# A change to a kernel

A Trainium2 kernel in raw Bass. Each change is traced through the code before it is run; then its result is given, and at the end why.

## The inputs

The reference program's inputs, by name, type and shape:

~~~text
x: float32 [3125, 64]
src: int32 [53125]
dst: int32 [53125]
edge_attr_16: float32 [53125, 16]
L0_gnn_W1: float32 [64, 64]
L0_gnn_b1: float32 [64]
L0_gnn_W2: float32 [64, 64]
L0_gnn_b2: float32 [64]
L0_gnn_gamma: float32 [64]
L0_gnn_beta: float32 [64]
L1_gnn_W1: float32 [64, 256]
L1_gnn_b1: float32 [256]
L1_gnn_W2: float32 [256, 256]
L1_gnn_b2: float32 [256]
L1_gnn_W3: float32 [256, 64]
L1_gnn_b3: float32 [64]
L2_gnn_enc_W: float32 [64, 64]
L2_gnn_enc_b: float32 [64]
L2_gnn_msg_W1: float32 [3, 144, 64]
L2_gnn_msg_b1: float32 [3, 64]
L2_gnn_msg_W2: float32 [3, 64, 64]
L2_gnn_msg_b2: float32 [3, 64]
L2_gnn_gru_Wih: float32 [3, 64, 192]
L2_gnn_gru_Whh: float32 [3, 64, 192]
L2_gnn_gru_bih: float32 [3, 192]
L2_gnn_gru_bhh: float32 [3, 192]
L2_gnn_ro_W1: float32 [64, 64]
L2_gnn_ro_b1: float32 [64]
L2_gnn_ro_W2: float32 [64, 64]
L2_gnn_ro_b2: float32 [64]
L3_gnn_W1: float32 [64, 64]
L3_gnn_a_src1: float32 [64]
L3_gnn_a_dst1: float32 [64]
L3_gnn_b1: float32 [64]
L3_gnn_W2: float32 [64, 64]
L3_gnn_a_src2: float32 [64]
L3_gnn_a_dst2: float32 [64]
L3_gnn_b2: float32 [64]
~~~

## The kernel

This version passes the check below. Parts that the changes do not touch are left out, as marked.

~~~python
from contextlib import ExitStack
import concourse.bass as bass
from concourse import mybir
F32 = mybir.dt.float32
I32 = mybir.dt.int32
U32 = mybir.dt.uint32
I16 = mybir.dt.int16
U8 = mybir.dt.uint8
BF16 = mybir.dt.bfloat16
F16 = mybir.dt.float16
F8 = mybir.dt.float8e5
ALU = mybir.AluOpType
ACT = mybir.ActivationFunctionType
AX = mybir.AxisListType
P = 128
N, E, D = 3125, 53125, 64
NT = -(-N // P)
NP = NT * P
COLS, GROUPS = 8, 4
SPAN = COLS * GROUPS
L = -(-E // P)
L = -(-L // SPAN) * SPAN
EP = P * L
NG = L // COLS
TRIPS = L // SPAN
# ... lines 26 to 32 left out
NC = -(-NP // CH)
# ... lines 34 to 38 left out
ZERO_W = L * D // NG
# ... lines 40 to 126 left out
class Hot:
    def __init__(self, hot):
        self.hot, self.u = hot, sum(hot)
        self.first = next(j for j in range(GROUPS) if hot[j])
# ... lines 131 to 144 left out
class Pass:
    def __init__(self, k, most, near, last, width=D):
        self.k, self.most, self.near, self.last, self.width = k, most, near, last, width
    def unit(self, i):
        return self.last if i == TRIPS - 1 else self.near if i == TRIPS - 2 else self.most
# ... lines 150 to 161 left out
CHUNKS_BEFORE = [sum(w.before(TRIPS) for w in PASSES[:k]) for k in range(len(PASSES) + 1)]
# ... lines 163 to 172 left out
EIGHTH = L * EF // 8
# ... lines 174 to 178 left out
def units_of(x):
    return (TRIPS + 1 - x) // 2
# ... lines 181 to 184 left out
def cols(c):
    return slice(c * CH, min(NP, (c + 1) * CH))
class Chain:
    def __init__(self, eng, sem):
        self.eng, self.sem, self.n = eng, sem, 0
    def link(self, ins):
        ins.then_inc(self.sem, 1)
        self.n += 1
        self.eng.wait_ge(self.sem, self.n)
# ... lines 194 to 197 left out
def build(nc, a, out):
    with ExitStack() as ctx:
        ctx.enter_context(nc.allow_non_contiguous_dma(reason="a few columns of one value per partition"))
        def sb(name, shape, dt=F32):
            return ctx.enter_context(nc.sbuf_tensor(name, shape, dt))
        def sem(name):
            return ctx.enter_context(nc.semaphore(name))
        def dram(name, shape, dt=F32):
            return nc.dram_tensor(name, shape, dt, kind="Internal").ap()
        tab = [dram(f"tab{k}", (NP, WG if k >= 5 else D)) for k in range(7)]
        qtab = [dram(f"qtab{l}", (NP, D)) for l in range(NLAYER)]
        adtab = [dram(f"adtab{l}", (NP, 2)) for l in range(2)]
        q_at_start = dram("q_at_start", (EP, D))
        ad_at_start = dram("ad_at_start", (EP, 2))
        sums = dram("sums", (EP + 1, D))
        sums_w = dram("sums_w", (EP + 1, WG))
        first_d = dram("first_d", (NP + 1, 1))
        kept = [dram(f"kept{q}", (TRIPS * P, len(TILES[q]) * UMAX * P // 2), I16) for q in range(len(TILES))]
        ef_mix = dram("ef_mix", (len(COMBOS) * EF, L * P), BF16)
        codes = dram("codes", (EACH + NPL, TRIPS * UMAX * P), U8)
        big = sb("big", [P, 8 * NP])
        PLACE = {0: 0, 2: 1, 3: 2, 4: 3, 5: 4, 7: 5, 6: 6, 1: 7}
        FM = [big[:, PLACE[k] * NP:(PLACE[k] + 1) * NP] for k in range(8)]
        spans = sb("spans", [P, NP])
        src_i = sb("src_i", [P, L], I32)
        dst_f = sb("dst_f", [P, L + 1])
        same = sb("same", [P, L])
        pen = sb("pen", [P, L])
        running_max = sb("running_max", [P, L + 1])
        ad_e = sb("ad_e", [P, L, 2])
        xN = sb("xN", [P, NT, D])
        nodes = sb("nodes", [P, NT * (W + WG)])
        yN = nodes[:, 0:NT * W].rearrange("p (t d) -> p t d", t=NT)
        gN = nodes[:, NT * W:].rearrange("p (t d) -> p t d", t=NT)
        ringG = sb("ringG", [P, RING, COLS * WG])
        cold_max = max(unit.cold(j) for way in PASSES[2:5] for unit in (way.most, way.near, way.last) for j in range(GROUPS))
        edge_side = sb("edge_side", [P, QRING * COLS * D + ERING * cold_max * P // 2])
        ringQ = edge_side[:, 0:QRING * COLS * D].rearrange("p (s n) -> p s n", s=QRING)
        ringE = edge_side[:, QRING * COLS * D:][:, 0:ERING * cold_max * P // 2].bitcast(BF16).rearrange(
            "p (s n) -> p s n", s=ERING)
        staged = TRIPS * UMAX
        pair_words = UMAX * P // 4
        hot_stage = big[:, 0:EACH * staged].bitcast(I32).rearrange("p (x n) -> p x n", x=EACH)
        stage = [big[:, m * EACH * staged:(m + 1) * EACH * staged].rearrange("p (x n) -> p x n", x=EACH)
                 for m in range(1, 6 + NPL)]
        codes_made = edge_side[:, 0:(EACH + NPL) * staged // 4].bitcast(U8).rearrange("p (x n) -> p x n", x=EACH + NPL)
        low = nodes[:, 0:EACH * pair_words].bitcast(U8).rearrange("p (x n) -> p x n", x=EACH)
        match = nodes[:, EACH * pair_words:2 * EACH * pair_words]
        dst_parts = nodes[:, 2 * EACH * pair_words:2 * EACH * pair_words + L + 1].bitcast(BF16).rearrange("p (x n) -> p x n", x=2)
        sets_end = 2 * NT * pair_words
        planes = big[:, sets_end:sets_end + NPL * pair_words].bitcast(U32).rearrange("p (x n) -> p x n", x=NPL)
        twins = sb("twins", [P, EACH, TRIPS, UMAX], I32)
        zero_row = sb("zero_row", [P, WG])
        opener = sb("opener", [P, 2 * 4 * D], F16)
        q_row = sb("q_row", [P, NLAYER, D])
        ad_row = sb("ad_row", [P, 2, 2])
        ident = sb("ident", [P, P])
        ones = sb("ones", [P, 1])
        node_i = sb("node_i", [P, NT], I32)
        node_f = sb("node_f", [P, NT])
# ... lines 258 to 264 stand in the diff
        deg = sb("deg", [P, NT])
        tmp = sb("tmp", [P, NT])
        top = sb("top", [P, NT])
        gap3 = sb("gap3", [P, NT, 3])
        start_i = sb("start_i", [P, NT], I32)
        end_i = sb("end_i", [P, NT], I32)
        dst_first = sb("dst_first", [P, 1], I32)
        tail = sb("tail", [P, 2])
        tail_i = sb("tail_i", [P, 2], I32)
        row_i = sb("row_i", [P, 1], I32)
        beside_i = sb("beside_i", [P, 2], I32)
        beside = sb("beside", [P, 2])
        below = sb("below", [P, 2])
        flag = sb("flag", [P, 6])
        stat = sb("stat", [P, NT])
        rstd = sb("rstd", [P, NT])
        eps = sb("eps", [P, 1])
        adN = sb("adN", [P, NT, 2])
        three = sb("three", [P, NT, 3])
        top_beside = sb("top_beside", [P, NT])
        pair = sb("pair", [P, 2, 2, COLS])
        expo = sb("expo", [P, 2, 2, COLS])
        alpha = sb("alpha", [P, COLS])
        tails = sb("tails", [P, W + 2])
        tail_max = sb("tail_max", [P, 2])
        last_of = sb("last_of", [P, 1])
        pen_row = sb("pen_row", [1, P + 1])
        last_row = sb("last_row", [1, P])
        val_row = sb("val_row", [1, P])
        car_row = sb("car_row", [1, 2, P])
        bn = sb("bn", [D, 8])
        bn_chunk = sb("bn_chunk", [D, NC, 6])
# ... lines 297 to 313 left out
        w_n = sb("w_n", [P, NLAYER, P])
        b_z, b_r = sb("b_z", [P, NLAYER, 2]), sb("b_r", [P, NLAYER, 2])
        b_n = sb("b_n", [P, NLAYER, 2])
        ro1, ro2, c_ro = sb("ro1", [P, W]), sb("ro2", [W, D]), sb("c_ro", [W, 1])
        ew_pq = sb("ew_pq", [D, 2 * D])
        gw = sb("gw", [D, 2, D])
        gwx = sb("gwx", [D, 2, WX])
        g_a = sb("g_a", [D, 2, 3])
        g_b0, g_b1 = sb("g_b0", [D, 1]), sb("g_b1", [P, D])
        def split_of(way):
            at, n = 5 * NP, 4 * way.width
            return big[:, at:at + NT * n // 2].bitcast(F16).rearrange("p (t j) -> p t j", t=NT)
        def tiles_of(s, ts):
            return big[:, (s * NT + ts.start) * pair_words:(s * NT + ts.stop) * pair_words]
        def hot_of(i):
            return [tiles_of(i % 2, range(t, t + 1)).bitcast(F8) for t in range(NT)]
        def parts_of(way):
            size = UMAX * 4 * way.width
            at = 5 * NP + NT * 2 * way.width
            home = big[:, at:at + size] if way.k else edge_side[:, 0:size]
            return home.rearrange("p (u n) -> p u n", u=UMAX)
        def bank_of(k, i, m):
            return m + CHUNKS * (i % 2) if k < 2 else m
        ef_raw = [edge_side[:, n * EIGHTH:(n + 1) * EIGHTH] for n in range(2)]
        ef_parts = ringE.rearrange("p s n -> p (s n)")[:, 0:3 * EIGHTH].rearrange("p (k n) -> p k n", k=3)
        zeros = gN.rearrange("p t d -> p (t d)")[:, 0:2 * L]
        dst_i = gN.rearrange("p t d -> p (t d)")[:, 2 * L:3 * L - 14].bitcast(I32)
        dst_tail = ad_e[:].rearrange("p l o -> p (l o)")[:, 0:14].bitcast(I32)
        ps = ctx.enter_context(nc.psum_tensor("ps", [P, 8, 512], F32))
        src_in, edges_in, x_in, weights_in = sem("src_in"), sem("edges_in"), sem("x_in"), sem("weights_in")
        hot_src_in, codes_ready, codes_out = sem("hot_src_in"), sem("codes_ready"), sem("codes_out")
        codes_in = [sem(f"codes_in{q}") for q in range(len(TILES))]
# ... lines 346 to 352 stand in the diff
        filled, done_a, done_v = sem("filled"), sem("done_a"), sem("done_v")
        vchain = sem("vchain")
        split_ready = sem("split_ready")
        hot_ready = sem("hot_ready")
        hot_kept, hot_fed = ([[sem(f"{name}{q}_{x}") for x in range(2)] for q in range(len(TILES))]
                             for name in ("hot_kept", "hot_fed"))
        ef_raw_in, ef_split, ef_mix_out = [sem(f"ef_raw_in{n}") for n in range(2)], sem("ef_split"), sem("ef_mix_out")
        w_e_split, w_e_in = sem("w_e_split"), sem("w_e_in")
        chunk_done, evicted, placed = sem("chunk_done"), sem("evicted"), sem("placed")
        unit_open = sem("unit_open")
        gathered = [sem(f"gathered{s}") for s in range(RING)]
        slot_open = [sem(f"slot_open{s}") for s in range(RING)]
        q_in = [sem(f"q_in{s}") for s in range(QRING)]
        ef_in = [sem(f"ef_in{s}") for s in range(ERING)]
        edge_product, q_filled = sem("edge_product"), sem("q_filled")
        edge_summed, clipped = sem("edge_summed"), sem("clipped")
        summed = sem("summed")
        gap_ready, weighted = sem("gap_ready"), sem("weighted")
        sums_in = [sem(f"sums_in{c}") for c in range(NC)]
        table_out, qtable_out = sem("table_out"), sem("qtable_out")
        q_scattered, q_row_in = sem("q_scattered"), sem("q_row_in")
        adtab_out, ad_scattered = sem("adtab_out"), sem("ad_scattered")
        ad_row_in, ad_in = sem("ad_row_in"), sem("ad_in")
        maxima_ready, maxima_turned = sem("maxima_ready"), sem("maxima_turned")
        carries_ready, carries_turned = sem("carries_ready"), sem("carries_turned")
        tail_gap, tail_scale, tails_ready = sem("tail_gap"), sem("tail_scale"), sem("tails_ready")
        bn_scale_ready, bn_done = sem("bn_scale_ready"), sem("bn_done")
        spread_ready, spread_done = sem("spread_ready"), sem("spread_done")
        prep_filled, prep_drained, prep_read = sem("prep_filled"), sem("prep_drained"), sem("prep_read")
        deg_ready, carried, node_weighted, normed = sem("deg_ready"), sem("carried"), sem("node_weighted"), sem("normed")
        out_done = sem("out_done")
        OPEN = 8
        def done(name, c):
            return (done_a if WHO[name] == "A" else done_v), DONE_AT[name, c]
        src_d, dst_d, x_d, ef_d = a["src"], a["dst"], a["x"], a["edge_attr_16"]
        FILL = lambda name, c: (filled, FILLED_AT[name, c])
        STATE = FM[1][D:P]
        pq = FM[6].rearrange("p (t d) -> p t d", t=NT)
# ... lines 391 to 396 stand in the diff
        def chunk(x, c, width=D):
            return x[:, tiles(c).start:tiles(c).stop, 0:width]
        def rows_of(k, g):
            return ringG[:, slot_of(k, g), 0:COLS * PASSES[k].width]
        def last_row_of(k):
            w = PASSES[k].width
            return rows_of(k, NG - 1)[:, (COLS - 1) * w:]
        def last_row_wide(k):
            return ringG[:, slot_of(k, NG - 1), (COLS - 1) * D:COLS * D + 1]
        ef_raw_d = ef_d.rearrange("f (h x) -> (f h) x", h=8)
        def ef_mix_d(k):
            return ef_mix[k * EF:(k + 1) * EF].rearrange("f (h x) -> (f h) x", h=8)
        sums_g = sums[0:EP].rearrange("(p l) d -> p (l d)", p=P)
        sums_wg = sums_w[0:EP].rearrange("(p l) d -> p (l d)", p=P)
        q_g = q_at_start.rearrange("(p l) d -> p (l d)", p=P)
        ad_g = ad_at_start.rearrange("(p l) d -> p (l d)", p=P)
        wih, whh = (a[f"L2_gnn_gru_W{n}"].rearrange("l k n -> k l n") for n in ("ih", "hh"))
        bih, bhh = (a[f"L2_gnn_gru_b{n}"].rearrange("l (g d) -> d l g", g=3) for n in ("ih", "hh"))
        weight_loads = [
            (w01[:], a["L0_gnn_W1"]), (w02[:], a["L0_gnn_W2"]),
            (c0[:, 0:1], a["L0_gnn_b1"].unsqueeze(1)), (c0[:, 1:2], a["L0_gnn_b2"].unsqueeze(1)),
            (c0[:, 2:3], a["L0_gnn_gamma"].unsqueeze(1)), (c0[:, 3:4], a["L0_gnn_beta"].unsqueeze(1)),
            (w11[:], a["L1_gnn_W1"]), (w12[:], a["L1_gnn_W2"].rearrange("(k p) n -> p k n", p=P)),
            (w13[:], a["L1_gnn_W3"].rearrange("(k p) n -> p k n", p=P)),
            (c1[:, 0:1], a["L1_gnn_b1"][0:P].unsqueeze(1)), (c1[:, 1:2], a["L1_gnn_b1"][P:HID].unsqueeze(1)),
            (c1[:, 2:3], a["L1_gnn_b2"][0:P].unsqueeze(1)), (c1[:, 3:4], a["L1_gnn_b2"][P:HID].unsqueeze(1)),
            (enc_w[:, D:P], a["L2_gnn_enc_W"]), (enc_b[D:P], a["L2_gnn_enc_b"].unsqueeze(1)),
            (w_pq[D:P, :, 0:D], a["L2_gnn_msg_W1"][:, 0:D, :].rearrange("l k n -> k l n")),
            (w_pq[D:P, :, D:2 * D], a["L2_gnn_msg_W1"][:, D:2 * D, :].rearrange("l k n -> k l n")),
            (w_m2[0:D], a["L2_gnn_msg_W2"].rearrange("l k n -> k l n")),
            (w_m2[D:W], a["L2_gnn_msg_b2"].unsqueeze(0)),
            (w_rz[0:D, :, 0:D], wih[:, :, D:2 * D]), (w_rz[0:D, :, D:P], wih[:, :, 0:D]),
# ... lines 429 to 456 left out
        def _(sp):
# ... lines 458 to 460 left out
            sp.dma_start(dst_i, dst_d[:, 0:L - 14]).then_inc(edges_in, 16)
            sp.dma_start(dst_tail, dst_d[:, L - 14:L]).then_inc(edges_in, 16)
            sp.dma_start(beside_i[1:P, 0:1], dst_d[0:P - 1, L - 1:L]).then_inc(edges_in, 16)
# ... lines 464 to 496 left out
            def trip(k, i, l=None):
                for j in range(GROUPS):
# ... lines 499 to 504 left out
                    if k and i + 2 < TRIPS:
                        feed_piece(k, i + 2, j)
                    store_sums(k, g)
                    if k == 0 and i + 2 < TRIPS:
                        keep_piece(i + 2, j)
                        if i + 3 < TRIPS:
                            load_codes(i + 3, j)
            def feed_piece(k, i, q):
                sp.wait_ge(chunk_done, CHUNKS_BEFORE[k] + PASSES[k].before(i - 1) if i >= 2 else
                           CHUNKS_BEFORE[k - 1] + PASSES[k - 1].before(TRIPS - 1 + i))
# ... lines 515 to 534 left out
            for i in range(FIRST_AT + 1, TRIPS):
# ... lines 536 to 542 left out
            for i in range(TRIPS):
# ... lines 544 to 548 left out
            for l in range(NLAYER):
# ... lines 550 to 566 left out
                for i in range(TRIPS):
                    trip(2 + l, i, l)
            for l in range(2):
# ... lines 570 to 584 left out
                for i in range(TRIPS):
# ... lines 586 to 590 left out
        def _(pool):
# ... lines 592 to 597 left out
            def scatter(table, index, in_ap):
                return pool.indirect_dma_start(out=table, out_offset=bass.IndirectOffsetOnAxis(ap=index, axis=0),
                                               in_=in_ap, in_offset=None, bounds_check=EP - 1, oob_is_err=False)
# ... lines 601 to 622 left out
            made(pool.memset(ident[:], 0.0), 1)
            made(pool.affine_select(out=ident[:], in_=ident[:], compare_op=ALU.not_equal, fill=1.0, base=0,
# ... lines 625 to 627 left out
            made(pool.iota(tail_i[:], pattern=[[1, 2]], base=L - 1, channel_multiplier=L), 5)
            made(pool.iota(row_i[:], pattern=[[1, 1]], base=0, channel_multiplier=1), 6)
            made(pool.iota(FM[1].bitcast(I32), pattern=[[1, NP]], base=0, channel_multiplier=0), 7)
# ... lines 631 to 658 left out
        def _(act):
# ... lines 660 to 696 left out
                    for x, m in enumerate(unit.chunks):
                        copied(x, m)
                    for x, m in enumerate(unit.chunks):
                        spread_bytes(x, m)
            def count_row(t):
                act.wait_ge(rows_in, t + 1)
                if t:
                    act.wait_ge(rows_used, t)
                nc.scalar.activation(running_max[:, 1:L + 1], ps[:, 6 + t % 2, 0:L], ACT.Sign, bias=node_half[:, t:t + 1],
                                     scale=-1.0, accum_out=count[:, t:t + 1])
                nc.scalar.copy(edge_row[:, t:t + 1], ps[:, 6 + t % 2, L:L + 1]).then_inc(rows_used, 1)
            def zero_starts(g):
                act.dma_start(q_g[:, g * ZERO_W:(g + 1) * ZERO_W], zeros[:, 0:ZERO_W]).then_inc(zeros_out, 16)
            def clip(l, g):
                act.wait_ge(edge_summed, l * NG + g + 1)
                nc.scalar.activation(rows_of(2 + l, g), rows_of(2 + l, g), ACT.Relu).then_inc(clipped, 1)
            def weigh(l, g):
                act.wait_ge(gap_ready, l * NG + g + 1)
                nc.scalar.activation(expo[:, g % 2], pair[:, g % 2], ACT.Exp).then_inc(weighted, 1)
                act.wait_ge(weighted, (l * NG + g) * (COLS + 2) + 1)
                rows = rows_of(5 + l, g).rearrange("p (u d) -> p u d", d=WG)
                at = g * COLS + 1
                nc.scalar.copy(rows[:, :, 0], running_max[:, at:at + COLS]).then_inc(weighted, 1)
                for u in range(COLS):
                    nc.scalar.activation(rows[:, u, 1:WG], rows[:, u, 1:WG], ACT.Copy, scale=expo[:, g % 2, 1, u:u + 1]
                                         ).then_inc(weighted, 1)
            def load_features(n):
                if n >= 2:
                    act.wait_ge(ef_split, n - 1)
                act.dma_start(ef_raw[n % 2], ef_raw_d[:, n * EIGHTH:(n + 1) * EIGHTH]).then_inc(ef_raw_in[n % 2], 16)
            def store_features(n):
                act.wait_ge(ef_split, n + 1)
# ... lines 729 to 741 stand in the diff
            def wanted_next(k, g):
                return g + 1 < NG and (g + 1) % GROUPS == PASSES[k].unit((g + 1) // GROUPS).first
            def act_pass(k):
                if k == 1:
                    act.wait_ge(split_ready, len(TILES) * 2)
                    load_features(0)
                    load_features(1)
                if PASSES[k].unit(0).first == 0:
                    evict(k, 0)
                for i in range(TRIPS):
                    for j in range(GROUPS):
                        g = i * GROUPS + j
                        if k == 1 and j == 1 and 1 <= i <= 8:
                            store_features(i - 1)
                            if i + 1 < 8:
                                load_features(i + 1)
                        if k == 0:
                            zero_starts(g)
                        elif 2 <= k < 5:
                            if wanted_next(k, g):
                                evict(k, (g + 1) // GROUPS)
                            clip(k - 2, g)
                            continue
                        elif k >= 5:
                            if wanted_next(k, g):
                                evict(k, (g + 1) // GROUPS)
                            weigh(k - 5, g)
                            continue
                        if wanted_next(k, g):
# ... lines 771 to 781 stand in the diff
                            count_row(t)
            def drain(out_ap, in_ap, fn, bias=0.0):
                return nc.scalar.activation(out_ap, in_ap, fn, bias=bias)
            def run_wave(phase, work):
                for name, c in wave(phase):
                    if WHO[name] == "A":
                        if is_filled(name):
                            act.wait_ge(*FILL(name, c))
                        work[name](c, cols(c)).then_inc(done_a, 1)
            def bank(c, lo=0, hi=D):
                n = cols(c)
                return ps[lo:hi, c, 0:n.stop - n.start]
            def turn_to(array, rows=D):
                return lambda c, n: drain(array[0:rows, n], bank(c, 0, rows), ACT.Copy)
            def deviation(out_ap, squares):
                return nc.scalar.activation(out_ap, squares, ACT.Sqrt, bias=eps[:], scale=1.0 / D)
            def std(prev):
                def go(c, n):
                    act.wait_ge(*done(prev, c))
                    t = tiles(c)
                    return deviation(rstd[:, t.start:t.stop], stat[:, t.start:t.stop])
                return go
            def square(prev):
                def go(c, n):
                    act.wait_ge(*done(prev, c))
                    return nc.scalar.activation(chunk(gN, c), chunk(yN, c), ACT.Square)
                return go
            def turned_banks(c, lo, hi):
                return ps[:, c, :].rearrange("p (t d) -> p t d", d=P)[:, 0:len(tiles(c)), lo:hi]
            def attention_table(c, n):
                nc.scalar.copy(chunk(gN, c, W), turned_banks(c, 0, W))
                nc.scalar.copy(chunk(adN, c, 2), turned_banks(c, W, WX))
# ... lines 814 to 818 left out
            act.dma_start(sums[EP:EP + 1, :], zeros[0:1, 0:D]).then_inc(zeros_out, 16)
            act.dma_start(sums_w[EP:EP + 1, :], zeros[0:1, 0:WG]).then_inc(zeros_out, 16)
# ... lines 821 to 828 left out
            nc.scalar.activation(enc_wide[D:P], ident[D:P, :], ACT.Identity, bias=enc_b[D:P], scale=0.0
# ... lines 830 to 894 left out
        def _(v):
# ... lines 896 to 899 left out
            def by_pieces(count, size, op):
                for n in range(0, size, size // count):
                    ins = op(slice(n, n + size // count))
                return ins
            def leaky(out_ap, in_ap):
                return v.scalar_tensor_tensor(out_ap, in_ap, SLOPE, in_ap, ALU.mult, ALU.max)
# ... lines 906 to 930 left out
            def make_codes():
# ... lines 932 to 940 left out
                link(v.tensor_scalar(of, odd.bitcast(U32), float(ODD - 1), 1.0, ALU.mult, ALU.add))
                link(v.tensor_tensor(keep[:, 0], keep[:, 0], keep[:, 2], ALU.mult))
                v.scalar_tensor_tensor(of[:, 0], of[:, 0], float(BIT_OF[0]), keep[:, 0], ALU.mult, ALU.mult)
                v.scalar_tensor_tensor(of[:, 1], of[:, 1], float(BIT_OF[1]), keep[:, 1], ALU.mult, ALU.mult)
                link(v.tensor_scalar(of[:, 2], of[:, 2], float(BIT_OF[2]), None, ALU.mult))
                for x in range(NPL):
                    ins = v.scalar_tensor_tensor(stage[5 + x], plane.bitcast(U32), float(x), of, ALU.is_equal, ALU.mult)
# ... lines 948 to 971 left out
            def make_match(x):
                each = match.bitcast(U8).rearrange("p (x n) -> p x n", x=EACH)
                return chain.mark(v.tensor_scalar(each[:, x], low[:, x], node_f[:, 0:1], float(MATCHED[x]),
                                                  ALU.is_equal, ALU.mult))
# ... lines 976 to 1051 left out
            def running(k, g, u, source, before):
                now = source[:, u * D:(u + 1) * D]
                c = g * COLS + u
                return v.scalar_tensor_tensor(now, before if u == 0 else source[:, (u - 1) * D:u * D],
                                              same[:, c:c + 1], now, ALU.mult, ALU.add)
# ... lines 1057 to 1059 left out
            def pooled_trip(k, i, beside=None):
                ahead = i + 2 if k == 0 and i + 2 < TRIPS else None
# ... lines 1062 to 1136 left out
            def weigh_up(l, g):
# ... lines 1138 to 1149 left out
                v.tensor_tensor(both, both, top_now.unsqueeze(1).to_broadcast([P, 2, COLS]), ALU.subtract
                                ).then_inc(gap_ready, 1)
            def attend_sums(l, g):
# ... lines 1153 to 1156 left out
                for u in range(COLS):
# ... lines 1158 to 1162 left out
                    ins = v.scalar_tensor_tensor(rows[:, u, 1:WG], before, expo[:, g % 2, 0, u:u + 1],
                                                 rows[:, u, 1:WG], ALU.mult, ALU.add)
# ... lines 1165 to 1179 left out
            def mean_out(x, width=D):
                st = off_mean[0:x.shape[0], 0:x.shape[1]]
                link(v.tensor_reduce(st, x, AX.X, ALU.add))
                link(v.scalar_tensor_tensor(x, st.unsqueeze(2).to_broadcast([x.shape[0], x.shape[1], width]), -1.0 / D, x,
                                            ALU.mult, ALU.add))
# ... lines 1185 to 1187 left out
            def spread(c):
                y = chunk(yN, c)
                link(v.tensor_tensor(chunk(gN, c), y, y, ALU.mult))
# ... lines 1191 to 1196 left out
            def norm(prefix, dst):
                def go(c):
# ... lines 1199 to 1202 left out
                    return v.tensor_tensor(chunk(dst, c), chunk(yN, c), wide(r), ALU.mult)
# ... lines 1204 to 1253 left out
            v.wait_ge(edges_in, 6 * 16)
            link(v.tensor_copy(dst_f[:, 0:L - 14], dst_i))
            link(v.tensor_copy(dst_f[:, L - 14:L], dst_tail))
            link(v.tensor_copy(dst_f[:, L:L + 1], row_i[:]))
            link(v.tensor_copy(dst_first[:], dst_i[:, 0:1]))
            link(v.tensor_copy(tail[:], tail_i[:]))
            link(v.tensor_copy(beside[:], beside_i[:]))
            link(v.tensor_tensor(same[:, 0:1], dst_f[:, 0:1], beside[:, 0:1], ALU.is_equal))
            link(v.tensor_tensor(same[:, 1:L], dst_f[:, 1:L], dst_f[:, 0:L - 1], ALU.is_equal))
            make_unit(1)
            pooled_trip(0, 0)
            link(v.tensor_scalar(pen[:], same[:], BIG, -BIG, ALU.mult, ALU.add))
            link(v.tensor_copy(FM[6], FM[1].bitcast(I32)))
            pooled_trip(0, 1)
            link(v.tensor_copy(below[:, 0:1], dst_f[:, 0:1]))
            link(v.memset(below[0:1, 0:1], -1.0))
            link(v.tensor_scalar(tmp[:, 0:1], beside[:, 1:2], 0.0, BIG, ALU.is_lt, ALU.mult))
            link(v.tensor_tensor(below[:, 1:2], beside[:, 1:2], tmp[:, 0:1], ALU.add))
            link(v.tensor_scalar(spans[:], FM[6], below[:, 0:1], None, ALU.is_gt))
            pooled_trip(0, 2)
            link(v.tensor_scalar(upto, FM[6], below[:, 1:2], None, ALU.is_gt))
            link(v.tensor_copy(dst_parts[:, 0], dst_f[:]))
            link(v.tensor_tensor(dst_parts[:, 1], dst_f[:], dst_parts[:, 0], ALU.subtract))
            v.tensor_tensor(marks, spans[:], upto, ALU.subtract).then_inc(rows_ready, 1)
            pooled_trip(0, 3)
            link(v.tensor_tensor(flag[:, 0:1], beside[:, 0:1], dst_f[:, 0:1], ALU.is_equal))
            link(v.tensor_tensor(flag[:, 1:2], beside[:, 1:2], dst_f[:, L - 1:L], ALU.is_equal))
            link(v.tensor_tensor(flag[:, 2:3], dst_f[:, 0:1], dst_f[:, L - 1:L], ALU.is_equal))
            link(v.tensor_tensor(flag[:, 3:4], flag[:, 0:1], flag[:, 1:2], ALU.mult))
            link(v.tensor_tensor(flag[:, 3:4], flag[:, 3:4], flag[:, 2:3], ALU.mult))
            v.tensor_scalar(flag[:, 4:5], flag[:, 3:4], BIG, -BIG, ALU.mult, ALU.add).then_inc(pens_ready, 1)
            for n in range(COUNT_TRIPS):
# ... lines 1286 to 1294 stand in the diff
            v.wait_ge(weights_in, 16 * len(weight_loads))
            link(v.tensor_scalar(centre[:], ident[0:D, 0:D], -1.0 / D, None, ALU.add))
# ... lines 1297 to 1312 stand in the diff
            link(v.tensor_scalar(FM[1], FM[1], tail[:, 0:1], None, ALU.is_le))
            v.scalar_tensor_tensor(spans[:], FM[6], tail[:, 1:2], FM[1], ALU.is_gt, ALU.mult).then_inc(spans_made, 1)
            def prepare_weights():
                link(v.tensor_copy(gwx[:, :, 1:W], gw[:]))
                mean_out(w13[:])
                mean_out(b13[:].unsqueeze(1))
                mean_out(ro2[:].unsqueeze(1))
                mean_out(gwx[:, 1:2, 1:W])
                mean_out(g_b1[:].unsqueeze(1))
            def prepare_edges():
                link(v.tensor_tensor(b_z[0:D, :, 0], b_z[0:D, :, 0], b_z[0:D, :, 1], ALU.add))
                link(v.tensor_tensor(b_r[D:P, :, 0], b_r[D:P, :, 0], b_r[D:P, :, 1], ALU.add))
                link(v.tensor_copy(w_e_parts[:, 0], w_e[:]))
                link(v.tensor_tensor(w_e[:], w_e[:], w_e_parts[:, 0], ALU.subtract))
                link(v.tensor_copy(w_e_parts[:, 1], w_e[:]))
                v.tensor_tensor(w_e_parts[:, 2], w_e[:], w_e_parts[:, 1], ALU.subtract).then_inc(w_e_split, 1)
            def first_sums(c):
                if c:
                    mean_out(chunk(xN, c - 1))
                return node_sums("l0_carry", 0, add_x)(c)
            def chunk_stats(c):
                v.wait_ge(*done("l0_w2", c))
                return v.bn_stats(bn_chunk[:, c, :], FM[2][0:D, c * CH:min(N, (c + 1) * CH)])
            v.wait_ge(prep_drained, 4)
            v.tensor_tensor(b_pq[:, 0, :], b_pq[:, 0, :], ps[:, 7, 3 * D + P:3 * D + 2 * P], ALU.add
                            ).then_inc(prep_read, 1)
            v.wait_ge(prep_read, 1)
            run_wave("gin0", {"l0_carry": first_sums, "l0_stats": chunk_stats})
            link(v.bn_aggr(bn[:, 0:2], bn_chunk[:].rearrange("p c s -> p (c s)")))
            v.sem_inc(bn_scale_ready, 1)
            mean_out(chunk(xN, NC - 1))
            v.wait_ge(bn_done, 1)
            link(v.reciprocal(bn[:, 4:5], bn[:, 3:4]))
            link(v.tensor_tensor(bn[:, 5:6], bn[:, 4:5], c0[:, 2:3], ALU.mult))
            link(v.tensor_tensor(bn[:, 6:7], bn[:, 0:1], bn[:, 5:6], ALU.mult))
            v.tensor_tensor(bn[:, 7:8], c0[:, 3:4], bn[:, 6:7], ALU.subtract).then_inc(bn_scale_ready, 1)
            run_wave("gin0_end", {"l0_back": onto_x("l0_back"), "l0_spread": squared("l0"), "l0_norm": norm("l0", xN)})
            split_table(1, xN[:].bitcast(U8))
            for i in range(TRIPS):
# ... lines 1352 to 1356 left out
                if i < 8:
# ... lines 1358 to 1362 left out
                    link(by_pieces(4, EIGHTH, lambda x: v.tensor_tensor(raw[:, x], raw[:, x], ef_parts[:, 0, x], ALU.subtract)))
                    link(v.tensor_copy(ef_parts[:, 1], raw))
                    by_pieces(4, EIGHTH, lambda x: v.tensor_tensor(
                        ef_parts[:, 2, x], raw[:, x], ef_parts[:, 1, x], ALU.subtract)).then_inc(ef_split, 1)
# ... lines 1367 to 1369 left out
            for l in range(NLAYER):
# ... lines 1371 to 1375 left out
                v.tensor_copy(gN[:, :, D], deg[:]).then_inc(deg_ready, 1)
                def cell(c, l=l):
# ... lines 1378 to 1381 left out
                    link(v.scalar_tensor_tensor(x, ps[D:P, c, 0:w], b_n[D:P, l, 1:2], FM[3][D:P, n], ALU.add,
                                                ALU.mult))
                    return v.tensor_tensor(x, x, ps[0:D, c, 0:w], ALU.add)
                def state(c, l=l):
# ... lines 1386 to 1388 left out
                    link(v.tensor_tensor(h, h, x, ALU.subtract))
                    link(v.tensor_tensor(h, h, FM[4][D:P, n], ALU.mult))
# ... lines 1391 to 1393 left out
            for l in range(2):
# ... lines 1395 to 1399 left out
                link(v.tensor_tensor_scan(ad_e[:, :, 0], same[:], ad_e[:, :, 0], ad_row[:, l, 0:1], ALU.mult, ALU.add))
# ... lines 1401 to 1414 left out
                v.tensor_tensor(tail_max[:, 1:2], running_max[:, L:L + 1], tail_max[:, 0:1], ALU.subtract
                                ).then_inc(tail_gap, 1)
                v.wait_ge(tail_scale, l + 1)
                link(v.tensor_scalar(tails[:, 0:W], last_row_of(k)[:, 1:WG], tail_max[:, 1:2], None, ALU.mult))
                link(v.tensor_tensor(tails[:, W:W + 1], tail_max[:, 0:1], last_of[:], ALU.mult))
# ... lines 1420 to 1422 left out
                link(v.tensor_scalar(beside_it, spanned[:, :, W + 1], BIG, -BIG, ALU.mult, ALU.add))
                link(v.tensor_tensor(beside_it, beside_it, spanned[:, :, W], ALU.add))
                link(v.tensor_tensor(top_beside[:], beside_it, itself, ALU.max))
                def node_maxima(c, k=k, own=own):
# ... lines 1427 to 1430 left out
                    return v.tensor_tensor(gap3[:, t], three[:, t], wide(top[:, t], 3), ALU.subtract)
                def attend(c, l=l):
# ... lines 1433 to 1435 left out
                    link(v.tensor_tensor(rows, rows, wide(gap3[:, t, 0], W), ALU.mult))
                    link(v.tensor_tensor(rows, rows, before_part[:, t], ALU.add))
                    link(v.tensor_tensor(y, y, gN[:, t, 1:W], ALU.add))
                    link(v.scalar_tensor_tensor(tmp[:, t], gN[:, t, W], 1e-16, gap3[:, t, 2], ALU.add, ALU.add))
                    link(v.reciprocal(tmp[:, t], tmp[:, t]))
                    if l == 0:
                        link(v.memset(gN[:, t, W:WG], 1.0))
                        return v.tensor_tensor(y, y, wide(tmp[:, t]), ALU.mult)
                    link(v.tensor_tensor(y, y, wide(tmp[:, t]), ALU.mult))
# ... lines 1445 to 1449 left out
            for c in range(NC):
                t = tiles(c)
                v.tensor_tensor(chunk(yN, c), chunk(yN, c), wide(rstd[:, t.start:t.stop]), ALU.mult).then_inc(normed, 1)
        @block.tensor
        def _(pe):
# ... lines 1455 to 1469 left out
            def turn(source, width=D):
                def go(c):
                    for j, t in enumerate(tiles(c)):
                        mm = pe.transpose(ps[0:width, c, j * P:(j + 1) * P], source[:, t, 0:width], ident[:])
# ... lines 1474 to 1479 left out
            def gathered_turned(l):
                def go(c):
                    pe.wait_ge(sums_in[c], 16 * len(tiles(c)) * (3 + l))
                    for j, t in enumerate(tiles(c)):
                        mm = pe.matmul(ps[0:W, c, j * P:(j + 1) * P], gN[:, t, 0:W], ident[:], start=False,
# ... lines 1485 to 1510 left out
            def fetch_piece(k, i, at, turn_of, q, unit, first=False):
# ... lines 1512 to 1514 left out
                if first:
# ... lines 1516 to 1522 left out
                for ms in ([[m] for m in unit.chunks] if by_chunk else [unit.chunks]):
                    for t in TILES[q]:
                        for m in ms:
                            if t == 0 and not first:
# ... lines 1527 to 1545 left out
            def fetch_unit(k, i, ats, unit, first=False):
                for q in range(len(TILES)):
                    fetch_piece(k, i, *ats, q, unit, first)
# ... lines 1549 to 1561 left out
            def message_pass(l):
# ... lines 1563 to 1572 left out
                with pe.Fori(0, (TRIPS - 3) // 2 - 1) as n:
                    for i in range(2, 4):
                        at, turn_of = trip_in(n, i)
                        for q in range(len(TILES)):
                            fetch_piece(k, i, at, turn_of, q, way.most)
                            edge_products(l, (q + 1) % ERING, (q + 1) % EBANKS, at(16, 16 * (loads + (q + 1) // ERING)),
                                          at(GROUPS, l * NG + q + 2 - GROUPS - EBANKS))
                for i, unit in ((TRIPS - 3, way.most), (TRIPS - 2, way.near), (TRIPS - 1, way.last)):
                    for q in range(len(TILES)):
                        fetch_piece(k, i, *trip_of(i), q, unit)
                        single((i - 1) * GROUPS + q + 1)
                for g in range((TRIPS - 1) * GROUPS + 1, NG):
                    single(g)
            fetch_unit(0, 0, trip_of(0), PASSES[0].most, True)
            fetch_most(0, COUNT_FROM)
            pe.wait_ge(rows_ready, 1)
            def row_product(t):
                if t >= 2:
                    pe.wait_ge(rows_used, t - 1)
                for x in range(2):
                    mm = pe.matmul(ps[:, 6 + t % 2, 0:L + 1], marks[:, t * P:(t + 1) * P], dst_parts[:, x], start=(x == 0),
                                   stop=(x == 1))
                mm.then_inc(rows_in, 1)
            for n in range(COUNT_TRIPS):
                for q in range(len(TILES)):
                    fetch_piece(0, COUNT_FROM + 1 + n, *trip_of(COUNT_FROM + 1 + n), q, PASSES[0].most)
                    row_product(n * GROUPS + q)
            for t in range(COUNT_TRIPS * GROUPS, NT):
                row_product(t)
            for q in range(len(TILES)):
                fetch_piece(0, TRIPS - 2, *trip_of(TRIPS - 2), q, PASSES[0].near)
                if q == 1:
# ... lines 1605 to 1611 stand in the diff
            pe.wait_ge(lasts_read, 1)
            pe.transpose(ps[:, 7, 0:D], enc_w[:], ident[0:D, 0:D])
            for l in range(2):
                mm = pe.transpose(ps[0:D, 7, (1 + l) * D:(2 + l) * D], gw[:, l, :], ident[0:D, 0:D])
            mm.then_inc(prep_filled, 1)
            pe.wait_ge(prep_drained, 3)
            at = 3 * D
            pe.matmul(ps[0:D, 7, at:at + P], turned[D:P, 0:D], w_pq[D:P, 0, :], start=True, stop=True)
            for l in range(2):
                pe.matmul(ps[0:D, 6, 4 * l:4 * l + 3], turned[0:D, (1 + l) * D:(2 + l) * D], g_a[:, l, :],
                          start=True, stop=True)
            pe.matmul(ps[:, 7, at + P:at + 2 * P], enc_wide[D:P, :], w_pq[D:P, 0, :], start=True, stop=True
                      ).then_inc(prep_filled, 1)
            pe.wait_ge(prep_read, 1)
            pe.wait_ge(prep_drained, 5)
            pe.wait_ge(summed, NG)
            pe.wait_ge(spans_made, 1)
            run_wave("gin0", {"l0_carry": carries(last_row_of(0)), "l0_T": turn(yN),
                              "l0_w1": product([(w01[:], FM[0][0:D])]), "l0_w2": product([(w02[:], FM[1][0:D])])})
            run_wave("gin0_end", {"l0_back": node_product(FM[1][0:D], centre[:], D)})
            fetch_unit(1, 0, trip_of(0), PASSES[1].most, True)
            fetch_most(1, TRIPS - 3)
            fetch_unit(1, TRIPS - 2, trip_of(TRIPS - 2), PASSES[1].near)
            fetch_unit(1, TRIPS - 1, trip_of(TRIPS - 1), PASSES[1].last)
            pe.wait_ge(summed, 2 * NG)
            run_wave("gin1", {
                "l1_carry": carries(last_row_of(1)), "l1_T": turn(yN),
                "l1_w1a": product([(w11[:, 0:P], FM[0][0:D])], P), "l1_w1b": product([(w11[:, P:HID], FM[0][0:D])], P),
                "l1_w2a": product([(w12[:, 0, 0:P], FM[1]), (w12[:, 1, 0:P], FM[2])], P),
                "l1_w2b": product([(w12[:, 0, P:HID], FM[1]), (w12[:, 1, P:HID], FM[2])], P),
                "l1_back": last_layer, "l2_T": turn(xN), "pq0": node_product(FM[1][0:D], ew_pq[:], 2 * D)})
            for c in range(NC):
# ... lines 1644 to 1662 left out
            for l in range(2):
                k = 5 + l
                fetch_unit(k, 0, trip_of(0), PASSES[k].most, True)
                fetch_most(k, TRIPS - 3)
                fetch_unit(k, TRIPS - 2, trip_of(TRIPS - 2), PASSES[k].near)
                fetch_unit(k, TRIPS - 1, trip_of(TRIPS - 1), PASSES[k].last)
                pe.wait_ge(maxima_ready, l + 1)
                pe.transpose(ps[0:1, 7, 0:P], running_max[:, L:L + 1], ident[:]).then_inc(maxima_turned, 1)
# ... lines 1671 to 1678 left out
def kernel(**inputs):
# ... lines 1680 to 1685 left out
    arrays["x"] = np.concatenate([x, np.zeros((NP - N, D), x.dtype)])
    arrays["src"] = np.concatenate([src, np.zeros(EP - E, src.dtype)]).reshape(P, L)
    arrays["dst"] = np.concatenate([dst, np.full(EP - E, N, dst.dtype)]).reshape(P, L)
    arrays["none"] = np.full((1, 1), -1, dst.dtype)
    by_trip = arrays["src"].T.reshape(TRIPS, SPAN, P)
    arrays["hot_src"] = np.stack([by_trip[:, ALL.columns(x)].reshape(P, -1) for x in range(EACH)])
    padded = np.concatenate([ef, np.zeros((EP - E, EF), ef.dtype)]).reshape(P, L, EF)
    arrays["edge_attr_16"] = np.ascontiguousarray(padded.transpose(2, 1, 0)).reshape(EF, L * P)
# ... lines 1694 to 1699 left out
~~~

## The check

Each version is built for the chip and then run in the instruction-level simulator with its race detector on. The run must end, and the outputs must be finite and agree with the reference within bounds. A version can fail by a data race, a semaphore race, a deadlock, NaN or inf, wrong values, a read of memory that it has not written, or a refusal by the build. The simulator fills memory that was never written with NaN and refuses most reads of bytes that still belong to an earlier tile.

## Change 1, to the kernel above

~~~diff
--- before.py
+++ after.py
@@ -258,7 +258,7 @@
         edge_row = sb("edge_row", [P, NT])
         count = sb("count", [P, NT])
         node_half = sb("node_half", [P, NT])
-        first = sb("first", [P, NT])
+        first = sb("first", [P, NT + 1])
         nxt = sb("nxt", [P, NT])
         has = sb("has", [P, NT])
         no_edge = sb("no_edge", [P, NT])
@@ -346,7 +346,8 @@
         consts_made, halves_made = sem("consts_made"), sem("halves_made")
         zero_made, zeros_out = sem("zero_made"), sem("zeros_out")
         rows_ready, rows_in, rows_used = sem("rows_ready"), sem("rows_in"), sem("rows_used")
-        first_ready, first_out, first_in = sem("first_ready"), sem("first_out"), sem("first_in")
+        first_ready, first_out, nxt_turned = sem("first_ready"), sem("first_out"), sem("nxt_turned")
+        first_turned, first_copied = sem("first_turned"), sem("first_copied")
         prep_done, span_rows_in, spans_made = sem("prep_done"), sem("span_rows_in"), sem("spans_made")
         pens_ready, pens_turned = sem("pens_ready"), sem("pens_turned")
         lasts_ready, lasts_turned, lasts_read = sem("lasts_ready"), sem("lasts_turned"), sem("lasts_read")
@@ -391,6 +392,7 @@
         upto, marks = (FM[1].bitcast(BF16)[:, x * NP:(x + 1) * NP] for x in range(2))
         turned = FM[2][:, 0:3 * D]
         enc_wide = FM[2][:, 3 * D:3 * D + P]
+        by_tile = FM[1][0:NT, 0:2 * P]
         before_part = FM[7][:, 0:NT * W].rearrange("p (t d) -> p t d", d=W)
         def chunk_of(table, c):
             return table.rearrange("(t p) d -> p t d", p=P)[:, tiles(c).start:tiles(c).stop]
@@ -729,13 +731,12 @@
                 for k, (x, _) in enumerate(COMBOS):
                     act.dma_start(ef_mix_d(k)[:, n * EIGHTH:(n + 1) * EIGHTH], ef_parts[:, x]).then_inc(ef_mix_out, 16)
             def store_first():
-                act.wait_ge(first_ready, 1)
-                act.dma_start(first_d[0:NP].rearrange("(t p) o -> p (t o)", p=P), first[:]).then_inc(first_out, 16)
+                act.wait_ge(first_copied, 1)
+                act.dma_start(first_d[0:NP].rearrange("(t p) o -> t (p o)", p=P), by_tile[:, 0:P]).then_inc(first_out, 16)
                 act.dma_start(first_d[NP:NP + 1], tail[P - 1:P, 1:2]).then_inc(first_out, 16)
-            def load_next():
+            def load_rows():
                 act.wait_ge(first_out, 32)
-                act.dma_start(nxt[:], first_d[1:NP + 1].rearrange("(t p) o -> p (t o)", p=P)).then_inc(first_in, 16)
-            def load_rows():
+                act.wait_ge(nxt_turned, 1)
                 row = first_d.rearrange("n o -> (n o)")
                 act.dma_start(FM[1], row[0:NP].partition_broadcast(P)).then_inc(span_rows_in, 16)
                 act.dma_start(FM[6], row[1:NP + 1].partition_broadcast(P)).then_inc(span_rows_in, 16)
@@ -771,11 +772,8 @@
                             evict(k, (g + 1) // GROUPS)
                         if k == 0 and COUNT_FROM <= i < COUNT_FROM + COUNT_TRIPS:
                             count_row((i - COUNT_FROM) * GROUPS + j)
-                    if k == 0 and i == TRIPS - 3:
+                    if k == 0 and i == TRIPS - 1:
                         store_first()
-                    if k == 0 and i == TRIPS - 2:
-                        load_next()
-                    if k == 0 and i == TRIPS - 1:
                         load_rows()
                     if k == 0 and i == COUNT_FROM + COUNT_TRIPS - 1:
                         for t in range(COUNT_TRIPS * GROUPS, NT):
@@ -1286,9 +1284,14 @@
                 pooled_trip(0, COUNT_FROM + n)
             v.wait_ge(rows_used, NT)
             link(v.tensor_scalar(count[:], count[:], 0.5, L / 2.0, ALU.mult, ALU.add))
-            v.scalar_tensor_tensor(first[:], edge_row[:], float(L), count[:], ALU.mult, ALU.add
+            link(v.memset(first[:, NT:NT + 1], float(EP)))
+            v.scalar_tensor_tensor(first[:, 0:NT], edge_row[:], float(L), count[:], ALU.mult, ALU.add
                                    ).then_inc(first_ready, 1)
             pooled_trip(0, 10)
+            v.wait_ge(first_turned, 1)
+            link(v.tensor_copy(by_tile[:, 0:P], ps[0:NT, 6, 0:P]))
+            link(v.tensor_copy(by_tile[:, P:2 * P - 1], ps[0:NT, 6, 1:P]))
+            v.tensor_copy(by_tile[:, 2 * P - 1:2 * P], ps[0:NT, 6, P:P + 1]).then_inc(first_copied, 1)
             v.wait_ge(pens_turned, 1)
             link(v.tensor_copy(pen_row[:, 0:P], ps[0:1, 7, 0:P]))
             v.tensor_scalar(last_row[:], pen_row[:, 1:P + 1], -1.0, None, ALU.is_lt).then_inc(lasts_ready, 1)
@@ -1297,16 +1300,17 @@
             pooled_trip(0, 11)
             v.wait_ge(lasts_turned, 1)
             v.tensor_copy(last_of[:], ps[:, 7, 0:1]).then_inc(lasts_read, 1)
-            v.wait_ge(first_in, 16)
-            link(v.tensor_tensor(has[:], nxt[:], first[:], ALU.is_gt))
-            link(v.tensor_tensor(deg[:], nxt[:], first[:], ALU.subtract))
+            v.wait_ge(nxt_turned, 1)
+            link(v.tensor_copy(nxt[:], ps[:, 6, 2 * P:2 * P + NT]))
+            link(v.tensor_tensor(has[:], nxt[:], first[:, 0:NT], ALU.is_gt))
+            link(v.tensor_tensor(deg[:], nxt[:], first[:, 0:NT], ALU.subtract))
             link(v.tensor_scalar(no_edge[:], has[:], BIG, -BIG, ALU.mult, ALU.add))
             link(v.tensor_scalar(tmp[:], nxt[:], -1.0 - EP, None, ALU.add))
             link(v.tensor_tensor(tmp[:], tmp[:], has[:], ALU.mult))
             link(v.tensor_scalar(tmp[:], tmp[:], float(EP), None, ALU.add))
             link(v.tensor_copy(end_i[:], tmp[:]))
             link(v.tensor_scalar(tmp[:], has[:], float(-SKIP), float(SKIP), ALU.mult, ALU.add))
-            link(v.tensor_tensor(tmp[:], tmp[:], first[:], ALU.add))
+            link(v.tensor_tensor(tmp[:], tmp[:], first[:, 0:NT], ALU.add))
             v.tensor_copy(start_i[:], tmp[:]).then_inc(prep_done, 1)
             pooled_trip(0, 12)
             v.wait_ge(span_rows_in, 32)
@@ -1605,7 +1609,12 @@
                     pe.wait_ge(rows_used, NT)
                     pe.wait_ge(pens_ready, 1)
                     pe.transpose(ps[0:1, 7, 0:P], flag[:, 4:5], ident[:]).then_inc(pens_turned, 1)
+            pe.wait_ge(first_ready, 1)
+            pe.transpose(ps[0:NT, 6, 0:P], first[:, 0:NT], ident[:])
+            pe.transpose(ps[0:NT, 6, P:2 * P], first[:, 1:NT + 1], ident[:]).then_inc(first_turned, 1)
             fetch_unit(0, TRIPS - 1, trip_of(TRIPS - 1), PASSES[0].last)
+            pe.wait_ge(first_copied, 1)
+            pe.transpose(ps[:, 6, 2 * P:2 * P + NT], by_tile[:, P:2 * P], ident[0:NT, 0:NT]).then_inc(nxt_turned, 1)
             pe.wait_ge(lasts_ready, 1)
             pe.transpose(ps[:, 7, 0:1], last_row[:], ones[0:1, :]).then_inc(lasts_turned, 1)
             pe.wait_ge(weights_in, 16 * len(weight_loads))
~~~

### Trace

1. The diff, in order.
 - `first` grows to [P, NT + 1].
 - `first_in` goes. `nxt_turned`, `first_turned` and `first_copied` come.
 - `by_tile` is FM[1][0:NT, 0:2P], an SBUF alias.
 - ACT `store_first` reads `by_tile`. `load_next` is removed, and `load_rows` also waits `nxt_turned`. `store_first` moves to the end of trip 12, where `load_rows` already was.
 - Vector sets `first[:, NT]` to EP. After trip 10 it copies PSUM bank 6 into `by_tile`. After trip 11 it reads `nxt` from bank 6, columns 256:281.
 - PE adds two transposes into bank 6 before the last fetch and one after it.

2. Numbers. N=3125 gives NT=25 and NP=3200. E=53125 gives L=416, TRIPS=13, NG=52 and EP=53248. The PE loop reaches `COUNT_FROM + COUNT_TRIPS`, and the next fetch is TRIPS-2=11, so that sum is 10. Vector runs trips 0 to 3 before the counting loop, so COUNT_FROM=4 and COUNT_TRIPS=6. That is 24 count rows in the loop and one after it, 25 in all.

3. Are the values right? The first transpose gives row t, column p = first[p, t]. The second gives row t, column p = first[p, t+1]. `by_tile[:, P:2P-1]` takes `ps[0:NT, 6, 1:P]`, which is the next node within a tile. Column 255 takes `ps[..., P:P+1]`, which is first[0, t+1]. For t=0 that is node 128, for t=12 node 1664, and for t=24 column NT, which is EP. The old source, `tail[P-1, 1:2]`, is 415+127*416+1 = 53248, the same number. The third transpose takes [25, 128] with a 25 by 25 identity into [128, 25], so nxt[p, t] is node t*128+p+1. The values agree.

4. Who owns the bytes of `by_tile`? It covers fp32 columns 0:256 of FM[1]. `upto` is bf16 0:3200, which is fp32 columns 0:1600, and `marks` is columns 1600:3200. Vector last reads `upto` when it makes `marks`. That instruction increments `rows_ready`, and `v.wait_ge(rows_used, NT)` follows through PE and ACT. The overwrite comes later, so it is ordered, and it misses `marks`. FM[1] also carried the live iota during the first trip, in the passing code.

5. Does `load_rows` overwrite FM[1] too early? `act.wait_ge(first_out, 32)` covers both stores, 16 each, so the DMA read of columns 0:128 is finished. `act.wait_ge(nxt_turned, 1)` covers PE's read of columns 128:256. PE reached that transpose after all row products, so `marks` is also free. FM[6] was last read by Vector for `upto`, before `first_copied`. Closed.

6. Does a cycle form?
 - PE waits `first_ready` after fetching trip 11. Vector gives it before trip 10, once `rows_used` is 25, and PE issued all 25 row products before that fetch.
 - Vector waits `first_turned` after trip 10, and trip 12's hot set is made at `ahead = i + 2` in trip 10.
 - PE fetches trip 12 without needing `first_copied`, and only then waits for it. Vector gives it before trip 11.
 - ACT evicts trip 12 through `wanted_next`, at or before trip 12's columns, and reaches `store_first` after the j loop. `load_rows` then needs only the DMA and a PE transpose whose waits are met.
 - Vector's `lasts_turned` wait follows `lasts_ready`, which follows `first_copied`. No cycle shows in the printed lines.

7. New semaphores. Each has one incrementing instruction and waits for 1: `first_turned`, `first_copied`, `nxt_turned`. The second transpose carries `first_turned`, and the Trainium skill's TensorE page states that matmuls complete in program order, so the first has landed too. The first two `by_tile` copies are linked before the third increments `first_copied`.

8. Is bank 6 free when the transposes start? Row 24 used bank 6. ACT reads it, and its last copy increments `rows_used` to 25. PE waited `rows_used, NT` at q == 1 of trip 11. Closed. The third transpose waits `first_copied`, so Vector's copies from bank 6 are finished.

9. Who next touches bank 6 after `nxt_turned`? Vector runs `v.tensor_copy(last_of[:], ps[:, 7, 0:1]).then_inc(lasts_read, 1)`, then `v.wait_ge(nxt_turned, 1)`, then reads `ps[:, 6, 2 * P:2 * P + NT]` over all partitions. PE waits `lasts_read, 1`, does three transposes into bank 7, waits `prep_drained, 3`, and runs `pe.matmul(ps[0:D, 6, 4 * l:4 * l + 3], ...)`. `lasts_read` is raised before Vector's bank 6 read, so it does not cover that read.

10. Does `prep_drained` cover it? Vector itself waits `prep_drained, 4` later, and the drains go into `turned` and `enc_wide` on ACT. ACT's printed waits from `store_first` up to there are `first_copied`, `first_out` and `nxt_turned`, all of which can be met before Vector's read. The lines around the ACT drains are left out. Nothing printed makes ACT wait `prep_done` or any other Vector increment made after the `nxt` copy. PE's `weights_in` wait is a DMA count. PE's `prep_read` and `spans_made` waits come after these matmuls.

11. Do the accesses touch? Columns 0:7 on partitions 0:64 against columns 256:281 on partitions 0:128 share no bytes, but they share bank 6 and quadrants 0 and 1. The PSUM page of the Trainium skill says a TensorE write against a VectorE read in one bank and quadrant collides even at disjoint columns, and that guarding must go by bank. In time the Vector copy should come well before three transposes and ACT drains, but that is timing and not a wait. The old code took `nxt` by DMA, with no Vector access to bank 6 here, so `lasts_read` sufficed for bank 7 alone.

12. Remaining places. The DMA pattern `(t p) o -> t (p o)` gives 25 rows of 128 and matches `by_tile[:, 0:P]`. `has`, `deg` and `tmp` use `first[:, 0:NT]`, width 25. `first` grows by 4 bytes per partition. Operands start at partition 0 and are legal for their engines.

13. Weighing. Values, deadlock, FM[1] reuse and the new semaphores close. The one access left open is Vector's `nxt` read of bank 6 against PE's preparatory matmuls in bank 6, which no printed wait orders. It is a possible conflict, and hidden ACT lines could close it. The forecast is a PSUM bank race, with a pass nearly as likely.

Verdict before the run: it fails with a data race (chance of passing: 45 in 100).

### Result

The version failed with a data race.

~~~text
PsumBankConflict: PSUM bank conflict (core 0): PE WRITE(ps) and the earlier DVE READ(ps) both use PSUM bank 6, partitions 0-31, and nothing orders them: the earlier instruction is DVE instruction #796 and engine PE is only synchronized with DVE instructions through #795.
Prior Instruction I-14951 : DVE TensorCopy wait:S[nxt_turned]>=1 out=[dt.float32@nxt_set:[[25, 128], [1, 25]]] in=[dt.float32@ps_set+3328:[[4096, 128], [1, 25]]]  update:S[vchain]++1
Current Instruction I-30195 :  PE Matmult out=[dt.float32@ps_set+3072:[[4096, 64], [1, 3]]] in=[dt.float32@g_a_set:[[6, 64], [1, 3]], dt.float32@big_set+3264:[[25600, 64], [1, 64]]] start_tensor_calc=True stop_tensor_calc=True tile_size=(64, 64) tile_position=(0, 0) 
~~~

## Trying a fix

Step 9 found this: #796, I-14951, is the `nxt` copy from bank 6, and I-30195 the first `g_a` product. `lasts_read` orders PE only through #795, the `last_of` copy. Linking the `nxt` copy before `last_of` makes the existing `lasts_read` wait cover both reads.

~~~diff
--- before.py
+++ after.py
@@ -1299,8 +1299,8 @@
             link(v.tensor_scalar(centre[:], ident[0:D, 0:D], -1.0 / D, None, ALU.add))
             pooled_trip(0, 11)
+            v.wait_ge(nxt_turned, 1)
+            link(v.tensor_copy(nxt[:], ps[:, 6, 2 * P:2 * P + NT]))
             v.wait_ge(lasts_turned, 1)
             v.tensor_copy(last_of[:], ps[:, 7, 0:1]).then_inc(lasts_read, 1)
-            v.wait_ge(nxt_turned, 1)
-            link(v.tensor_copy(nxt[:], ps[:, 6, 2 * P:2 * P + NT]))
             link(v.tensor_tensor(has[:], nxt[:], first[:, 0:NT], ALU.is_gt))
             link(v.tensor_tensor(deg[:], nxt[:], first[:, 0:NT], ALU.subtract))
~~~

The linked `nxt` copy now finishes before the instruction that raises `lasts_read`, and PE waits for that before the bank 6 products. PE issues the `nxt_turned` transpose before waiting for `lasts_ready`, and needs only `first_copied`, so the new order adds no cycle. No count, byte or semaphore changes. The remaining risk is a second conflict after this point, perhaps in left-out lines that use `FM[1]` or bank 6. Chance of passing: 88 in 100.

The patched version passed the check.

The run confirms that the linked `nxt` copy ahead of `last_of` orders the pair, and that no further fault shows in the simulator; the patched version was not run on a chip. The patch cures the fault and keeps the change, giving up only PE's freedom to start what follows its `lasts_read` wait, the transposes into bank 7 included, before that copy. The forecast's "needs only `first_copied`" is too narrow: that transpose also stands behind `fetch_unit(0, TRIPS - 1, ...)` and its waits.

## Why change 1 failed

The deciding rule is the one that step 11 takes from the PSUM page of the Trainium skill: guard by bank and quadrant, not by address. Before the change `nxt` came by DMA under `first_in`, so `lasts_read` had no `nxt` read of bank 6 to cover. By that page a real overlap raises `PSUM_COLLISION` and mostly returns wrong reads; whether a chip would overlap here was not run.

The trace in hindsight. Steps 9 to 11 decided it, and they hold. The failing run settles the doubt of step 10 over the left-out ACT lines, and with it step 13's "hidden ACT lines could close it": they do not order the pair.

Step 6 said "in the printed lines" and rested partly on left-out lines for the position of the last evict; the passing run of the patched version shows no deadlock there. Step 13's "a pass nearly as likely" gave weight to unseen lines, although step 10 had found no printed wait.

To carry over. When a change adds a PSUM read next to an existing read-done increment, check every later access by another engine to that bank and quadrant, a read as well as a write, even at disjoint columns. Either the increment it waits for comes after the new read completes, or another wait orders it after that read.
